# A change to a kernel

A Trainium2 kernel in raw Bass. Each change is traced through the code before it is run; then its result is given, and at the end why.

## The inputs

From the reference program:

~~~python
kernel_name = 'mk_cond_seq_d1_seqx_r4_7206e9'
~~~

The reference program's inputs, by name, type and shape:

~~~text
x: float32 [16, 256, 256]
cond_1024: float32 [16, 256]
L0_cond_W_ada: float32 [256, 256]
L0_cond_b_ada: float32 [256]
L0_cond_ln1_g: float32 [256]
L0_cond_ln1_b: float32 [256]
L0_cond_Wqkv: float32 [3072, 256]
L0_cond_qn_g: float32 [64]
L0_cond_qn_b: float32 [64]
L0_cond_kn_g: float32 [64]
L0_cond_kn_b: float32 [64]
L0_cond_Wout: float32 [256, 1024]
L0_cond_mlp_g: float32 [256]
L0_cond_mlp_b: float32 [256]
L0_cond_Wgate: float32 [8, 256]
L0_cond_fc1s: float32 [8, 1024, 256]
L0_cond_b1s: float32 [8, 1024]
L0_cond_fc2s: float32 [8, 256, 1024]
L0_cond_b2s: float32 [8, 256]
~~~

## The kernel

This version passes the check below. Parts that the changes do not touch are left out, as marked.

~~~python
import numpy as np
import concourse.bass as bass
from concourse import mybir
from contextlib import ExitStack
F32 = mybir.dt.float32
F32R = mybir.dt.float32r
BF16 = mybir.dt.bfloat16
I32 = mybir.dt.int32
U32 = mybir.dt.uint32
ALU = mybir.AluOpType
ACT = mybir.ActivationFunctionType
AX = mybir.AxisListType
P = 128
B, N, D = 16, 256, 256
H, HD = 16, 64
# ... lines 16 to 19 left out
TT = N // P
DC = D // P
HC = DD // P
UNITS = H // 2
GU = UNITS // 2
GW = GU * 2 * HD
# ... lines 26 to 40 left out
    cur, nxt, prv = 0 <= b < B, b + 1 < B, 1 <= b <= B
# ... lines 42 to 54 left out
        cur, nxt, prv = 0 <= b < B, b + 1 < B, 1 <= b <= B
        for hp, pos, name, who in batch_slots(b):
# ... lines 57 to 62 left out
        for hp, live in ((0, cur or b < 0), (4, nxt or prv)):
# ... lines 64 to 76 left out
def through(kind, b, key):
    if isinstance(b, int):
# ... lines 79 to 83 left out
def bank_free(b, key):
    bi = b if isinstance(b, int) else FIRST_LOOPED + 1
# ... lines 86 to 88 left out
    if isinstance(b, int):
# ... lines 90 to 94 left out
def slot_bank(b, key):
    return COUNTS["bank", b if isinstance(b, int) else FIRST_LOOPED, key]
def has_second(b):
    return not isinstance(b, int) or b + 2 < B
def xh_before(b, hp):
    if hp == 0:
        return 0
    return min(b + 2, B) if isinstance(b, int) else b + 2
# ... lines 103 to 106 left out
class Need:
    def __init__(self, eng):
        self.eng = eng
    def __call__(self, sem, count):
        if isinstance(count, int) and count <= 0:
            return
        self.eng.wait_ge(sem, count)
def over_batches(eng, batch):
    batch(-1, cur=False, nxt=True, prv=False)
    batch(0, cur=True, nxt=True, prv=False)
    batch(1, cur=True, nxt=True, prv=True)
    with eng.Fori(FIRST_LOOPED, LAST_LOOPED + 1) as b:
        batch(b, cur=True, nxt=True, prv=True)
# ... lines 120 to 126 stand in the diff
        def sb(name, shape, dt=F32):
            return place[0].enter_context(nc.sbuf_tensor(name, shape, dt))
        def ps(name, shape):
            return ctx.enter_context(nc.psum_tensor(name, shape, F32))
        def sem(name):
            return ctx.enter_context(nc.semaphore(name))
        rows_dram = nc.dram_tensor("rows_dram", [TOK, ROW], F32, kind="Internal").ap()
        NV = vecs.shape[1]
        NCON = consts.shape[1]
# ... lines 136 to 138 left out
        ident = con[:, 0:P]
# ... lines 140 to 150 left out
        NH = 4 * GU * 2
        tok = sb("tok", [P, TT, D])
        xh2 = sb("xh2", [P, TT, D])
# ... lines 154 to 167 left out
        wada_sb = sb("wada_sb", [P, DC, D])
        bias1 = sb("bias1", [P, DC, B])
        w_hi = sb("w_hi", [P, DC, 3 * H * HD], F32R)
        w_lo = sb("w_lo", [P, DC, 3 * H * HD], F32R)
        wo_sb = sb("wo_sb", [P, UNITS, D])
        wo_hi = sb("wo_hi", [P, UNITS, D], F32R)
        wo_lo = sb("wo_lo", [P, UNITS, D], F32R)
        wg_sb = sb("wg_sb", [P, DC, E])
        x_sb = sb("x_sb", [P, TT, D])
        xr_sb = sb("xr_sb", [P, TT, D])
        xh = sb("xh", [P, TT, D])
# ... lines 179 to 185 stand in the diff
        ssum = sb("ssum", [P, NH])
        V = [sb(f"V{i}", [P, TT, GW]) for i in range(2)]
        ones = sb("ones", [P, HD])
# ... lines 189 to 192 left out
        prob = [sb(f"prob{i}", [P, 2 * TT * N]) for i in range(2)]
# ... lines 194 to 230 left out
        W1, W2 = DC * DD, HC * D
# ... lines 232 to 235 left out
        w2_hi = [sb(f"w2_hi{i}", [P, HC, D], F32R) for i in range(2)]
        w2_lo = [sb(f"w2_lo{i}", [P, HC, D], F32R) for i in range(2)]
        b2_sb = sb("b2_sb", [P, E, D])
# ... lines 239 to 257 left out
        ysum = sb("ysum", [P, 2, D])
        yout = [sb(f"yout{i}", [P, KT, D]) for i in range(2)]
        pq = ps("pq", [P, 512])
        ch = [ps(f"ch{i}", [P, 512]) for i in range(2)]
        mx = ps("mx", [P, 1024])
        sc = ps("sc", [P, 1024])
# ... lines 264 to 270 stand in the diff
        xr_in = sem("xr_in")
        tok_out = sem("tok_out")
# ... lines 273 to 276 left out
        shift_done = sem("shift_done")
        bias1_ready = sem("bias1_ready")
# ... lines 279 to 286 stand in the diff
        hi_ready = sem("hi_ready")
        pre_scored = sem("pre_scored")
# ... lines 289 to 297 left out
        wo_ready = sem("wo_ready")
# ... lines 299 to 371 left out
        fc2_done = sem("fc2_done")
# ... lines 373 to 384 stand in the diff
            return nc.tensor.matmul(psum, l_hi, r_hi, start=False, stop=last)
        fc2_bank = (sc[:, 0:D], sc[:, 512:512 + D], av[:, 0:D], pq[:, 0:D])
# ... lines 387 to 394 left out
        def w_lo_wait(eng, layer, e):
            if isinstance(e, int) and e == 0:
# ... lines 397 to 399 left out
        def is_last(e):
            return isinstance(e, int) and e == E - 1
        def next_pair(pair, par):
            return pair + 1 if par else pair
# ... lines 404 to 407 left out
        def store_rows(sp, b):
            Need(sp)(xh2_ready, b)
            r = (rows_dram[bass.ds((b - 1) * N, N)] if not isinstance(b, int)
                 else rows_dram[(b - 1) * N:b * N])
            sp.dma_start(r[:, 0:D].rearrange("(t p) d -> p t d", p=P), xh2[:, :, :]).then_inc(row_out, 16)
        def phase23_sync(sp):
            need = Need(sp)
            sp.wait_ge(logits_ready, 1)
            sp.dma_start(b2_sb[:, :, :].rearrange("p e d -> p (e d)"),
                         b2s.rearrange("(o e) d -> o (e d)", o=1).to_broadcast([P, E * D])).then_inc(b2_in, 16)
            def load(e, par):
                src = experts[e] if isinstance(e, int) else experts[bass.ds(e, 1)].rearrange("o p n -> p (o n)")
                sp.dma_start(fcw[par][:, :], src[:, 0:W1 + W2]).then_inc(fc_in[par], 16)
            load(0, 0)
            load(1, 1)
            sp.dma_start(b1_sb[:, :, :], experts[:, :, W1 + W2:W1 + W2 + HC].rearrange("e p n -> p e n")).then_inc(b1_in, 16)
            sp.wait_ge(gates_ready, 1)
            sp.dma_start(rows_dram[:, D:ROW].rearrange("(t p) e -> p t e", p=P), gates[:, :, :]).then_inc(gates_out, 16)
            store_rows(sp, B)
            def expert(e, par):
                w_lo_wait(sp, 2, e)
# ... lines 429 to 431 left out
            with sp.Fori(1, E // 2 - 1) as i:
                expert(i * 2, 0)
                expert(i * 2 + 1, 1)
        def phase23_pool(pool, refine):
            refine(B - 1, 4, 1)
# ... lines 437 to 440 left out
            def gather(e):
# ... lines 442 to 444 left out
                for k in range(KT):
                    nc.gpsimd.indirect_dma_start(
                        out=got[par][:, k, :], out_offset=None, in_=rows_dram,
                        in_offset=bass.IndirectOffsetOnAxis(ap=index[:, e * KT + k:e * KT + k + 1].bitcast(U32), axis=0),
                        compute_op=ALU.bypass).then_inc(first_gathered[k] if isinstance(e, int) and e == 0 else gathered[par], 16)
            gather(0)
            gather(1)
            for e in range(E):
# ... lines 453 to 456 left out
                for k in range(KT):
                    pool.wait_ge(y_ready, e * KT + k + 1)
                    nc.gpsimd.indirect_dma_start(
# ... lines 460 to 462 left out
                        compute_op=ALU.add).then_inc(scattered, 16)
            pool.wait_ge(scattered, 16 * KT * E)
        def phase23_scalar(act, power_guess):
# ... lines 466 to 468 left out
            def split_w1(pair, par):
                act.wait_ge(fc_in[par], (pair + 1) * 16)
                nc.scalar.activation(flat(w1_hi), raw_w(par)[0], ACT.Copy).then_inc(w1_hi_ready, 1)
            def split_w2(par):
                nc.scalar.activation(flat(w2_hi[par]), raw_w(par)[1], ACT.Copy).then_inc(w2_hi_ready, 1)
# ... lines 474 to 487 left out
            nc.scalar.activation(gT_hi[:, 0, :], gT[:, 0, :], ACT.Copy).then_inc(first_hi_ready, 1)
# ... lines 489 to 501 left out
        def phase23_tensor(pe):
# ... lines 503 to 540 left out
            def expert(e, pair, par):
# ... lines 542 to 554 left out
                if not is_last(e):
                    pe.wait_ge(gathered[1 - par], (next_pair(pair, par) + 1 - par) * (16 * KT))
# ... lines 557 to 573 left out
        def phase23_vector(dve, chain, last_rows):
# ... lines 575 to 579 left out
            V_.tensor_tensor(gates[:, :, :], logit[:, :, :], top3, ALU.subtract).then_inc(logits_ready, 1)
# ... lines 581 to 583 left out
            V_.tensor_tensor(gates[:, :, :], gates[:, :, :], top3, ALU.mult).then_inc(gates_ready, 1)
# ... lines 585 to 634 left out
            V_.tensor_tensor(rank[:, :, :], rank_a[:, :, :], above[:, :, :], ALU.add).then_inc(rank_ready, 1)
# ... lines 636 to 652 left out
            V_.tensor_tensor(flat(w1_lo), w1, flat(w1_hi).bitcast(F32), ALU.subtract).then_inc(first_w1_lo_ready, 1)
            dve.wait_ge(w2_hi_ready, 1)
            V_.tensor_tensor(flat(w2_lo[0]), w2, flat(w2_hi[0]).bitcast(F32), ALU.subtract).then_inc(first_w2_lo_ready, 1)
# ... lines 656 to 669 left out
            def low_part(lo, full, hi, ready):
                V_.tensor_tensor(lo, full, hi.bitcast(F32), ALU.subtract).then_inc(ready, 1)
            dve.wait_ge(first_transposed, 1)
            V_.tensor_scalar(gT[:, 1, :], ch[1][:, :], vec[:, MLP_G + 1:MLP_G + 2], vec[:, MLP_B + 1:MLP_B + 2],
                             ALU.mult, ALU.add).then_inc(first_other_full, 1)
# ... lines 675 to 679 left out
            V_.tensor_tensor(gT_lo[:, 0, :], gT[:, 0, :], gT_hi[:, 0, :].bitcast(F32), ALU.subtract).then_inc(gT_lo_ready, 1)
            def expert(e, pair, par):
                if not (isinstance(e, int) and e == 0):
                    dve.wait_ge(g_transposed, e)
                column = (got[par][:, :, D + e] if isinstance(e, int)
                          else got[par][:, :, bass.ds(e + D, 1)].rearrange("p k o -> p (k o)"))
# ... lines 686 to 699 left out
                for k in range(KT):
                    dve.wait_ge(fc2_done, e * KT + k + 1)
                    if k == 0 and not (isinstance(e, int) and e < 2):
                        dve.wait_ge(scattered, (e - 1) * (16 * KT))
                    b2 = b2_sb[:, e, :] if isinstance(e, int) else flat(b2_sb)[:, bass.ds(e * D, D)]
                    w = row_w[:, par, k:k + 1]
                    V_.tensor_tensor(ysum[:, k % 2, :], fc2_bank[k], b2, ALU.add).then_inc(fc2_read, 1)
                    dve.wait_ge(fc2_read, e * KT + k + 1)
                    V_.tensor_scalar(yout[par][:, k, :], ysum[:, k % 2, :], w, None, ALU.mult).then_inc(y_ready, 1)
            over_experts(dve, expert)
        def times_rstd(par, c):
            r = rstd[par][:, c * 8:(c + 1) * 8].rearrange("p (h o) -> p h o", o=1).to_broadcast([P, 8, HD])
            return nc.vector.tensor_tensor(qn[par][:, c, :].rearrange("p (h d) -> p h d", d=HD),
                                     raw[:, c, :].rearrange("p (h d) -> p h d", d=HD), r, ALU.mult)
        def sync_batch(sp):
            need = Need(sp)
            def batch(b, cur, nxt, prv):
                if has_second(b):
                    need(xh_ready, b + 2)
                    sp.dma_start(x_sb[:, :, :], x[bass.ds(b + 2, 1)].rearrange("o (t p) d -> p (o t) d", p=P)
                                 if not isinstance(b, int) else x[b + 2].rearrange("(t p) d -> p t d", p=P)).then_inc(x_in, 16)
                if prv:
                    need(dve_read, through("dve", b, (0, 2)))
                    dst = (out[bass.ds(b - 1, 1)].rearrange("o (t p) d -> p (o t) d", p=P)
                           if not isinstance(b, int) else out[b - 1].rearrange("(t p) d -> p t d", p=P))
                    sp.dma_start(dst, tok[:, :, :]).then_inc(tok_out, 16)
                if cur:
                    src = (x[bass.ds(b, 1)].rearrange("o (t p) d -> p (o t) d", p=P)
                           if not isinstance(b, int) else x[b].rearrange("(t p) d -> p t d", p=P))
                    sp.dma_start(xr_sb[:, :, :], src).then_inc(xr_in, 16)
                if prv and not (isinstance(b, int) and b == B):
                    store_rows(sp, b)
            return batch
        @block.sync
# ... lines 734 to 749 stand in the diff
            phase23_sync(sp)
        @block.gpsimd
        def _(pool):
            need = Need(pool)
            def refine(b, hp, extra=0):
                count = through("newton", b, hp) + extra
                n = NH + 4
                dst, v, y, a = rstd[1 if hp == 0 else 0][:, 0:n], var[:, 0:n], guess[:, 0:n], na[:, 0:n]
                need(guess_ready, count)
                nc.gpsimd.tensor_tensor(a, y, y, ALU.mult).then_inc(pool_step, 1)
                need(pool_step, count * 3 - 2)
                nc.gpsimd.tensor_tensor(a, a, v, ALU.mult).then_inc(pool_step, 1)
                need(pool_step, count * 3 - 1)
                nc.gpsimd.tensor_tensor(a, three_halves[:, 0:n], a, ALU.subtract).then_inc(pool_step, 1)
                need(pool_step, count * 3)
                need(qn_ready, b * 2 + (0 if hp == 0 else 1))
                need(xh_ready, xh_before(b, hp))
                need(xh2_ready, rows_before(b, hp) + extra)
# ... lines 768 to 788 stand in the diff
                    par = (hp + 1) % 2
                    if (cur and hp > 0) or (hp == 0 and prv):
                        need(prob_ready, u)
# ... lines 792 to 797 stand in the diff
                        nc.gpsimd.tensor_tensor(qk_lo[par][:, :], qkT[par][:, :], qk_hi[par][:, :].bitcast(F32), ALU.subtract).then_inc(lo_ready, 1)
                    if (cur and hp > 1) or (hp == 0 and prv):
# ... lines 800 to 811 stand in the diff
        def _(act):
            need = Need(act)
# ... lines 814 to 820 left out
                nc.scalar.activation(guess[:, 0:n], log_var[:, 0:n], ACT.Exp, scale=-0.5).then_inc(guess_ready, 1)
            nc.scalar.preload_act_table_set("natural_log_exp_and_others")
# ... lines 823 to 836 stand in the diff
                name, t = CHUNKS[key]
                g = group_of(b, hp)
                need(slot_filled, through("slot", b, key))
                if name != "v":
                    c = 2 * t + pos
                    need(qn_ready, g)
                    nc.scalar.activation(raw[:, c, :], bank[:, :], ACT.Copy)
                    need(chunk_summed, through("chunk", b, key) - 2)
                    nc.scalar.activation(sq[c % 2][:, :], bank[:, :], ACT.Square).then_inc(act_read, 1)
                else:
                    need(attended, (g - 1) * GU)
                    nc.scalar.activation(V[1 if hp in ODD_STEPS else 0][:, t, :], bank[:, :], ACT.Copy).then_inc(act_read, 1)
            def batch(b, cur, nxt, prv):
                for hp in range(UNITS):
# ... lines 851 to 854 left out
                    if ahead:
# ... lines 856 to 860 left out
                                             bias=vec[:, BK:BK + 1], scale=vec[:, GK:GK + 1]).then_inc(qk_evacuated, 1)
# ... lines 862 to 871 stand in the diff
                        need(slot_filled, through("slot", b, (6, 0)))
                        nc.scalar.activation(tokT[:, :, :].rearrange("p c n -> p (c n)"),
                                             ch[slot_bank(b, (6, 0))][:, :], ACT.Copy).then_inc(act_read, 1)
# ... lines 875 to 880 left out
                    if cur:
                        need(scored, u + 1)
                        need(attended, u - 1)
                        nc.scalar.activation(prob[hp % 2][:, :], sc[:, :], ACT.Exp, scale=HD ** -0.5).then_inc(prob_ready, 1)
                    if (cur and hp > 0) or (hp == 0 and prv):
# ... lines 886 to 888 left out
                        nc.scalar.activation(o_hi[:, (hp - 1) % UNITS, :], oT[(hp - 1) % 2][:, :], ACT.Copy).then_inc(o_hi_ready, 1)
# ... lines 890 to 893 left out
                    if hp == 1 and nxt:
# ... lines 895 to 898 left out
                        for c in range(DC):
                            bias = (bias1[:, c, b + 1:b + 2] if isinstance(b, int) else bias1[:, c, bass.ds(b + 1, 1)])
# ... lines 901 to 906 left out
        def _(dve):
            need = Need(dve)
# ... lines 909 to 914 stand in the diff
                chain(nc.vector.reciprocal(sig[:, :, :], sig[:, :, :]))
                nc.vector.tensor_tensor(silu[:, :, :], sig[:, :, :], condT_sb[:, :, :], ALU.mult).then_inc(silu_ready, 1)
                dve.wait_ge(con_in, 16)
                nc.vector.tensor_scalar(neg_ident[:, :], ident, -1.0, None, ALU.mult).then_inc(consts_ready, 1)
                nc.vector.tensor_copy(same_b[:, :], same_expert).then_inc(consts_ready, 1)
            def shift():
                dve.wait_ge(shift_done, 1)
                for c in range(DC):
# ... lines 923 to 941 stand in the diff
                ins.then_inc(dve_step, 1)
# ... lines 943 to 948 left out
            def token_rows(b):
                need(rstd_ready, through("newton", b, 4))
                need(row_out, (b - 1) * 16)
                for t in range(TT):
                    ins = nc.vector.tensor_scalar(xh2[:, t, :], tok[:, t, :], mv[:, 2 + t, 0:1],
                                                  rstd[0][:, NH + 2 + t:NH + 3 + t], ALU.subtract, ALU.mult)
                ins.then_inc(xh2_ready, 1)
            def normalise(b, hp):
                g = b * 2 + (1 if hp == 0 else 2)
                need(rstd_ready, through("newton", b, hp))
                need(qk_transposed, (g - 1) * GU)
# ... lines 960 to 962 left out
            def input_rows(factors):
                for t in range(TT):
                    ins = nc.vector.tensor_scalar(xh[:, t, :], x_sb[:, t, :], mv[:, t, 0:1],
                                                  factors[:, NH + t:NH + t + 1], ALU.subtract, ALU.mult)
                ins.then_inc(xh_ready, 1)
            def last_stats():
                row_stats(tok, 2)
                nc.vector.tensor_scalar(var[:, NH + 2:NH + 4], mv[:, 2:4, 1], 0.5, 0.5 * EPS, ALU.mult, ALU.add).then_inc(var_ready, 1)
            def last_rows():
                need(row_out, (B - 1) * 16)
                need(rstd_ready, through("newton", B - 1, 4) + 1)
                for t in range(TT):
                    ins = nc.vector.tensor_scalar(xh2[:, t, :], tok[:, t, :], mv[:, 2 + t, 0:1],
                                                  rstd[0][:, NH + 2 + t:NH + 3 + t], ALU.subtract, ALU.mult)
                ins.then_inc(xh2_ready, 1)
            def head_sums(b, hp, pos):
                name, t = CHUNKS[hp, pos]
                c = 2 * t + pos
                need(act_read, through("act", b, (hp, pos)))
                nc.vector.tensor_reduce(ssum[:, c * 8:(c + 1) * 8],
                                        sq[c % 2][:, :].rearrange("p (h d) -> p h d", d=HD), AX.X, ALU.add).then_inc(chunk_summed, 1)
            need(x_in, 16)
            row_stats(x_sb, 0)
            nc.vector.tensor_scalar(var[:, NH:NH + 2], mv[:, 0:2, 1], 0.5, 0.5 * EPS, ALU.mult, ALU.add).then_inc(var_ready, 1)
            need(rstd_ready, 1)
            input_rows(rstd[1])
            def batch(b, cur, nxt, prv):
                last_entry = isinstance(b, int) and b == B
                for hp in range(UNITS):
                    u = b * UNITS + hp
                    if hp == 1 and prv:
# ... lines 994 to 997 left out
                        nc.vector.tensor_tensor(tok[:, :, :].rearrange("p t d -> p (t d)"), xr_sb[:, :, :].rearrange("p t d -> p (t d)"),
# ... lines 999 to 1015 stand in the diff
                        o = oT[(hp - 1) % 2]
                        nc.vector.tensor_tensor(av[:, N:2 * N], av[:, N:2 * N], rec[:, :], ALU.mult).then_inc(error_done, 1)
                        nc.vector.tensor_tensor(o_raw[:, :], av[:, 0:N], rec[:, :], ALU.mult).then_inc(rough_done, 1)
                        need(error_done, u)
                        need(rough_done, u)
                        nc.vector.scalar_tensor_tensor(o[:, :], av[:, N:2 * N], 2.0, o_raw[:, :], ALU.subtract, ALU.mult).then_inc(divided, 1)
# ... lines 1022 to 1026 left out
                    if hp == 6 and prv:
                        need(slot_filled, through("slot", b, (6, 1)))
                        dst = (logit[:, (b - 1) * TT:b * TT, :].rearrange("p t e -> p (t e)") if isinstance(b, int)
                               else logit[:, :, :].rearrange("p t e -> p (t e)")[:, bass.ds((b - 1) * TT * E, TT * E)])
                        nc.vector.tensor_copy(dst, ch[slot_bank(b, (6, 1))][:, 0:TT * E]).then_inc(dve_read, 1)
                    if (cur and nxt) or (cur and hp < UNITS - 1) or (nxt and hp == UNITS - 1):
                        need(pre_scored, u + 2)
                        need(scored, u)
                        nc.vector.tensor_reduce(m[(hp + 1) % 2][:, :], mx[:, :].rearrange("p (a j) -> p a j", a=4),
# ... lines 1036 to 1041 stand in the diff
                        token_rows(b)
                    if hp == 6 and has_second(b):
# ... lines 1044 to 1055 left out
                    if (hp == 0 and cur) or (hp == 4 and (nxt or prv) and not last_entry):
                        need(rstd_ready, through("newton", b, hp) - 1)
                        if hp == 4:
                            nc.vector.tensor_scalar(var[:, NH:NH + 4], mv[:, :, 1], 0.5, 0.5 * EPS, ALU.mult, ALU.add)
                        if cur if hp == 0 else nxt:
                            need(chunk_summed, through("chunk", b, (hp, 1)))
                        ins = nc.vector.tensor_scalar(var[:, 0:NH], ssum[:, :], 0.5 / HD, 0.5 * EPS, ALU.mult, ALU.add)
# ... lines 1063 to 1068 stand in the diff
                if not isinstance(b, int):
                    chain.base = (b - FIRST_LOOPED) * per
                batch(b, cur, nxt, prv)
                if not isinstance(b, int):
                    assert chain.n - before == per, chain.n - before
                    chain.base = per * (LAST_LOOPED - FIRST_LOOPED)
            over_batches(dve, counted)
            phase23_vector(dve, chain, last_rows)
# ... lines 1077 to 1082 stand in the diff
                for c in range(DC):
                    ins = nc.tensor.matmul(av[:, mc * B:(mc + 1) * B], wada_sb[:, c, mc * P:(mc + 1) * P], silu[:, c, :],
# ... lines 1085 to 1092 left out
            def chunk(b, hp, pos):
                bank = take_bank(b, (hp, pos))
                name, t = CHUNKS[hp, pos]
                if pos == 0:
# ... lines 1097 to 1107 stand in the diff
                                       w_hi[:, c, col:col + GW], w_lo[:, c, col:col + GW], c == 0, c == DC - 1)
                ins.then_inc(slot_filled, 1)
            def transposed(bank, rows):
                for c in range(DC):
                    for t in range(TT):
                        ins = nc.tensor.transpose(bank[:, c * N + t * P:c * N + (t + 1) * P], rows[:, t, c * P:(c + 1) * P], ident)
                ins.then_inc(slot_filled, 1)
            def batch(b, cur, nxt, prv):
                for hp in range(UNITS):
# ... lines 1117 to 1122 stand in the diff
                        need(qn_ready, b * 2 + (hp + 1) // GU + 1)
                        need(qk_evacuated, u + 1)
                        for c, at in ((0, 0), (2, 1), (1, 2), (3, 3)):
                            ins = nc.tensor.transpose(pq[:, at * P:(at + 1) * P], qn[gpar][:, c, i * P:(i + 1) * P], ident)
# ... lines 1127 to 1133 left out
                    if (cur and hp > 0) or (hp == 0 and prv):
                        need(prob_ready, u)
                        need(divided, u - 1)
                        i = (hp - 1) % GU
                        gpar = ((hp - 1) // GU) % 2
                        if i == 0:
                            need(act_read, through("act", b, (1, 1)) if hp == 5 else through("act", b, (0, 0)) - 1)
                            if isinstance(b, int) and b == 0:
                                need(ones_ready, 2)
                        for jt in range(TT):
                            for hh in range(2):
                                at = hh * TT * N + jt * N
                                nc.tensor.matmul(av[hh * HD:(hh + 1) * HD, 0:N], V[gpar][:, jt, i * P + hh * HD:i * P + (hh + 1) * HD],
                                                 prob[(hp - 1) % 2][:, at:at + N], start=(jt == 0), stop=(jt == TT - 1))
                        need(prob_summed, u)
                        for hh in range(2):
                            ins = nc.tensor.matmul(av[hh * HD:(hh + 1) * HD, N:2 * N], ones[:, :], prob_sum[(hp - 1) % 2][:, hh, :],
                                                   start=True, stop=True)
                        ins.then_inc(attended, 1)
                    if cur:
# ... lines 1154 to 1157 left out
                        for hh in range(2):
                            both = sc[:, hh * TT * N:(hh + 1) * TT * N].rearrange("p (j i n) -> p j i n", j=TT, i=TT)
                            for it in range(TT):
                                nc.tensor.matmul(both[:, :, it, :], m[par][:, hh * TT + it:hh * TT + it + 1].to_broadcast([P, P]),
                                                 neg_ident[:, :].rearrange("p (o n) -> p o n", o=1).to_broadcast([P, TT, P]),
                                                 start=(it == 0), stop=False)
                        for jt in range(TT):
                            keys = slice(N + jt * P, N + (jt + 1) * P)
                            for k_part, q_part in ((qk_lo, qk_hi), (qk_hi, qk_lo), (qk_hi, qk_hi)):
                                for hh in range(2):
                                    rows = slice(hh * HD, (hh + 1) * HD)
                                    at = hh * TT * N + jt * N
                                    ins = nc.tensor.matmul(sc[:, at:at + N], k_part[par][rows, keys], q_part[par][rows, 0:N], start=False,
                                                           stop=(k_part is qk_hi and q_part is qk_hi and jt == TT - 1))
                        ins.then_inc(scored, 1)
# ... lines 1173 to 1178 stand in the diff
                                at = (hh * TT + it) * N
                                ins = nc.tensor.matmul(mx[:, at:at + N], qk_hi[npar][rows, it * P:(it + 1) * P], qk_hi[npar][rows, N:2 * N],
# ... lines 1181 to 1196 left out
                    if hp == 0 and prv:
                        bank = take_bank(b, (0, 2))
                        need(o_split, u - 1)
                        if isinstance(b, int) and b == 1:
                            need(wo_ready, 2 * UNITS)
                        for t in range(TT):
                            for pair in range(UNITS):
                                if t == 0 and pair == UNITS - 1:
                                    need(o_split, u)
                                ins = three_passes(bank[:, t * D:(t + 1) * D], o_hi[:, pair, t * P:(t + 1) * P], o_lo[:, pair, t * P:(t + 1) * P],
                                                   wo_hi[:, pair, :], wo_lo[:, pair, :], pair == 0, pair == UNITS - 1)
# ... lines 1208 to 1210 left out
def kernel(**inputs):
    import concourse.bacc as bacc
    from concourse.bass_utils import run_bass_kernel_spmd
    a = {k.removeprefix("L0_cond_"): np.asarray(v) for k, v in inputs.items()}
    def by_partition(w):
        return np.ascontiguousarray(w.reshape(-1, P, w.shape[-1]).transpose(1, 0, 2))
    def columns(v):
        return v.reshape(-1, P).T
# ... lines 1219 to 1224 stand in the diff
    p = np.arange(P)
    same = (p[:, None] % E == p[None, :] % E)
    consts = np.concatenate([np.eye(P), same, same & (p[:, None] < p[None, :]),
                             np.broadcast_to(np.arange(32), (P, 32)), p[:, None],
                             p[:, None] % 8 == np.arange(8), p[:, None] // 8 == np.arange(4 * KT)], axis=1).astype(np.float32)
    arrays = {
        "x": a["x"],
# ... lines 1232 to 1238 stand in the diff
        "b2s": a["b2s"],
        "consts": consts,
# ... lines 1241 to 1243 left out
    out = nc.dram_tensor("out", (B, N, D), F32, kind="ExternalOutput").ap()
    build(nc, *aps, out)
    r = run_bass_kernel_spmd(nc, [arrays], core_ids=[0])
    return r.results[0]["out"]
~~~

## The check

Each version is built for the chip and then run in the instruction-level simulator with its race detector on. The run must end, and the outputs must be finite and agree with the reference within bounds. A version can fail by a data race, a semaphore race, a deadlock, NaN or inf, wrong values, a read of memory that it has not written, or a refusal by the build. The simulator fills memory that was never written with NaN and refuses most reads of bytes that still belong to an earlier tile.

## Change 1, to the kernel above

~~~diff
--- before.py
+++ after.py
@@ -120,7 +120,7 @@
     batch(B - 2, cur=True, nxt=True, prv=True)
     batch(B - 1, cur=True, nxt=False, prv=True)
     batch(B, cur=False, nxt=False, prv=True)
-def build(nc, x, condT, w_adaT, vecs, w_qkvT, w_outT, w_gateT, experts, b2s, consts, out):
+def build(nc, x, condT, w_adaT, vecs, w_qk, w_vT, w_outT, w_gateT, experts, b2s, consts, out):
     ctx = ExitStack()
     with ctx:
         place = [ctx]
@@ -179,7 +179,7 @@
         hT = sb("hT", [P, DC, N])
         hT_hi = sb("hT_hi", [P, DC, N], F32R)
         hT_lo = sb("hT_lo", [P, DC, N], F32R)
-        w_means = sb("w_means", [P, 4, 4 * GU])
+        centring = sb("centring", [P, P])
         raw = sb("raw", [P, 4, GW])
         sq = [sb(f"sq{i}", [P, GW]) for i in range(2)]
         qn = [sb(f"qn{i}", [P, 4, GW]) for i in range(2)]
@@ -264,7 +264,9 @@
         av = ps("av", [P, 512])
         con_in = sem("con_in")
         cond_in = sem("cond_in")
-        wqk_in = [[sem(f"wqk_in{g}{c}") for c in range(DC)] for g in range(2)]
+        wqk_in = [[sem(f"wqk_in{g}{a}") for a in range(2)] for g in range(2)]
+        centring_parts = sem("centring_parts")
+        centring_ready = sem("centring_ready")
         wv_in = sem("wv_in")
         wsmall_in = sem("wsmall_in")
         x_in = sem("x_in")
@@ -279,8 +281,8 @@
         w_centred = sem("w_centred")
         wqk_hi_ready = sem("wqk_hi_ready")
         wv_hi_ready = sem("wv_hi_ready")
-        w_lo_first_ready = sem("w_lo_first_ready")
-        w_lo_rest_ready = sem("w_lo_rest_ready")
+        wqk_lo_ready = sem("wqk_lo_ready")
+        wv_lo_ready = sem("wv_lo_ready")
         ones_ready = sem("ones_ready")
         qk_transposed = sem("qk_transposed")
         qk_evacuated = sem("qk_evacuated")
@@ -373,12 +375,14 @@
         fc2_read = sem("fc2_read")
         y_ready = sem("y_ready")
         block = ctx.enter_context(nc.Block())
-        def raw_qk(g, c):
-            return (prob[g][:, :] if c == 0 else qn[1][:, 2 * g:2 * g + 2, :].rearrange("p a n -> p (a n)")).rearrange("p (a n) -> p a n", a=2)
+        def raw_qk(g, a):
+            return prob[g][:, :] if a == 0 else qn[1][:, 2 * g:2 * g + 2, :].rearrange("p a n -> p (a n)")
+        def centred_qk(a, c):
+            return (mx, sc)[a][:, c * GW:(c + 1) * GW]
         def raw_v(c):
             return V[c][:, :, :].rearrange("p t n -> p (t n)")
-        def split_qk(w, g, c):
-            return w[:, c, 0:2 * H * HD].rearrange("p (a g n) -> p g a n", a=2, g=2)[:, g, :, :]
+        def split_qk(w, g, a, c):
+            return w[:, c, (2 * a + g) * GW:(2 * a + g + 1) * GW]
         def three_passes(psum, l_hi, l_lo, r_hi, r_lo, first, last):
             nc.tensor.matmul(psum, l_lo, r_hi, start=first, stop=False)
             nc.tensor.matmul(psum, l_hi, r_lo, start=False, stop=False)
@@ -734,16 +738,15 @@
         def _(sp):
             sp.dma_start(x_sb[:, :, :], x[0].rearrange("(t p) d -> p t d", p=P)).then_inc(x_in, 16)
             sp.dma_start(con[:, :], consts).then_inc(con_in, 16)
+            sp.dma_start(raw_qk(0, 0), w_qk[0]).then_inc(wqk_in[0][0], 16)
             sp.dma_start(condT_sb[:, :, :], condT).then_inc(cond_in, 16)
             sp.dma_start(wada_sb[:, :, :], w_adaT).then_inc(cond_in, 16)
             sp.dma_start(vec[:, :], vecs).then_inc(cond_in, 16)
-            for g in range(2):
-                for c in range(DC):
-                    src = w_qkvT[:, c, 0:2 * H * HD].rearrange("p (a g n) -> p g a n", a=2, g=2)[:, g, :, :]
-                    sp.dma_start(raw_qk(g, c), src).then_inc(wqk_in[g][c], 16)
-                if g == 0:
-                    for c in range(DC):
-                        sp.dma_start(raw_v(c), w_qkvT[:, c, 2 * H * HD:3 * H * HD]).then_inc(wv_in, 16)
+            sp.dma_start(raw_qk(0, 1), w_qk[1]).then_inc(wqk_in[0][1], 16)
+            for c in range(DC):
+                sp.dma_start(raw_v(c), w_vT[:, c, :]).then_inc(wv_in, 16)
+            for a in range(2):
+                sp.dma_start(raw_qk(1, a), w_qk[2 + a]).then_inc(wqk_in[1][a], 16)
             sp.dma_start(wo_sb[:, :, :], w_outT).then_inc(wsmall_in, 16)
             sp.dma_start(wg_sb[:, :, :], w_gateT).then_inc(wsmall_in, 16)
             over_batches(sp, sync_batch(sp))
@@ -768,21 +771,15 @@
                 nc.gpsimd.tensor_tensor(dst, a, y, ALU.mult).then_inc(rstd_ready, 1)
             nc.gpsimd.memset(three_halves[:, :], 1.5).then_inc(ones_ready, 1)
             need(ones_ready, 1)
+            need(centring_parts, 4)
+            pool.wait_ge(con_in, 16)
+            nc.gpsimd.tensor_tensor(centring[:, :], centring[:, :], ident, ALU.add).then_inc(centring_ready, 1)
             refine(-1, 0)
             nc.gpsimd.memset(ones[:, :], 1.0).then_inc(ones_ready, 1)
             for c in range(DC):
                 pool.wait_ge(wv_hi_ready, c + 1)
                 ins = nc.gpsimd.tensor_tensor(w_lo[:, c, 2 * H * HD:], raw_v(c), w_hi[:, c, 2 * H * HD:].bitcast(F32), ALU.subtract)
-                ins.then_inc(w_lo_rest_ready, 1)
-            for c in range(DC):
-                pool.wait_ge(wqk_hi_ready, DC + c + 1)
-                nc.gpsimd.tensor_tensor(split_qk(w_lo, 1, c), raw_qk(1, c), split_qk(w_hi, 1, c).bitcast(F32),
-                                        ALU.subtract).then_inc(w_lo_rest_ready, 1)
-            def split_wout(pair):
-                pool.wait_ge(wsmall_in, 32)
-                nc.gpsimd.tensor_copy(wo_hi[:, pair, :], wo_sb[:, pair, :]).then_inc(wo_ready, 1)
-                pool.wait_ge(wo_ready, 2 * pair + 1)
-                nc.gpsimd.tensor_tensor(wo_lo[:, pair, :], wo_sb[:, pair, :], wo_hi[:, pair, :].bitcast(F32), ALU.subtract).then_inc(wo_ready, 1)
+                ins.then_inc(wv_lo_ready, 1)
             def batch(b, cur, nxt, prv):
                 for hp in range(UNITS):
                     u = b * UNITS + hp
@@ -792,6 +789,8 @@
                         need(attended, u - 2)
                         pr = prob[(hp - 1) % 2][:, :].rearrange("p (h t n) -> p h t n", h=2, t=TT)
                         nc.gpsimd.tensor_tensor(prob_sum[(hp - 1) % 2][:, :, :], pr[:, :, 0, :], pr[:, :, 1, :], ALU.add).then_inc(prob_summed, 1)
+                    if isinstance(b, int) and b == 0 and hp == 1:
+                        refine(b, 0)
                     if (cur and nxt) or (cur and hp < UNITS - 1) or (nxt and hp == UNITS - 1):
                         need(hi_ready, u + 2)
                         need(scored, u)
@@ -800,12 +799,10 @@
                         for pair in ((hp - 2,) if hp else (UNITS - 2, UNITS - 1)):
                             need(o_hi_ready, u - 1 if pair != UNITS - 1 else u)
                             nc.gpsimd.tensor_tensor(o_lo[:, pair, :], oT[pair % 2][:, :], o_hi[:, pair, :].bitcast(F32), ALU.subtract).then_inc(o_split, 1)
-                    if hp == 0 and cur:
+                    if hp == 0 and cur and not (isinstance(b, int) and b == 0):
                         refine(b, 0)
                     if hp == 5 and (nxt or prv) and not (isinstance(b, int) and b == B):
                         refine(b, 4)
-                    if isinstance(b, int) and b == 0:
-                        split_wout(hp)
             over_batches(pool, batch)
             phase23_pool(pool, refine)
         @block.scalar
@@ -823,14 +820,14 @@
             power_guess(-1, 0)
             act.wait_ge(cond_in, 48)
             nc.scalar.activation(sig[:, :, :], condT_sb[:, :, :], ACT.Exp, scale=-1.0).then_inc(cond_exp_done, 1)
-            def weights_high(g):
+            def weights_high(g, a):
                 for c in range(DC):
-                    act.wait_ge(w_centred, DC * g + c + 1)
-                    nc.scalar.activation(split_qk(w_hi, g, c), raw_qk(g, c), ACT.Copy).then_inc(wqk_hi_ready, 1)
-                if g == 0:
-                    act.wait_ge(wv_in, DC * 16)
-                    for c in range(DC):
-                        nc.scalar.activation(w_hi[:, c, 2 * H * HD:], raw_v(c), ACT.Copy).then_inc(wv_hi_ready, 1)
+                    act.wait_ge(w_centred, (2 * g + a) * DC + c + 1)
+                    nc.scalar.activation(split_qk(w_hi, g, a, c), centred_qk(a, c), ACT.Copy).then_inc(wqk_hi_ready, 1)
+            def value_weights_high():
+                act.wait_ge(wv_in, DC * 16)
+                for c in range(DC):
+                    nc.scalar.activation(w_hi[:, c, 2 * H * HD:], raw_v(c), ACT.Copy).then_inc(wv_hi_ready, 1)
             def chunk(b, hp, pos):
                 key = (hp, pos)
                 bank = ch[slot_bank(b, key)]
@@ -862,10 +859,17 @@
                         need(scored, u)
                         need(qk_evacuated, u + 2)
                         nc.scalar.activation(qk_hi[par][:, :], qkT[par][:, :], ACT.Copy).then_inc(hi_ready, 1)
-                    if isinstance(b, int) and b < 0 and hp in (2, 5):
-                        weights_high(0 if hp == 2 else 1)
+                    if isinstance(b, int) and b < 0 and hp == 1:
+                        weights_high(0, 0)
+                    if isinstance(b, int) and b < 0 and hp == 2:
+                        weights_high(0, 1)
+                        value_weights_high()
+                    if isinstance(b, int) and b < 0 and hp == 5:
+                        weights_high(1, 0)
                     if hp == 5 and (nxt or prv) and not (isinstance(b, int) and b == B):
                         power_guess(b, 4)
+                    if isinstance(b, int) and b < 0 and hp == 5:
+                        weights_high(1, 1)
                     if live:
                         chunk(b, hp, 0)
                     if hp == 6 and prv:
@@ -909,6 +913,9 @@
             chain = Chain(dve, dve_step)
             nc.vector.memset(mv[:, :, :], 1.0)
             chain(nc.vector.memset(var[:, :], 1.0))
+            for r in range(2):
+                for c in range(2):
+                    nc.vector.memset(centring[r * HD:(r + 1) * HD, c * HD:(c + 1) * HD], -1.0 / HD if r == c else 0.0).then_inc(centring_parts, 1)
             def silu_of_condition():
                 dve.wait_ge(cond_exp_done, 1)
                 chain(nc.vector.tensor_scalar(sig[:, :, :], sig[:, :, :], 1.0, None, ALU.add))
@@ -923,19 +930,16 @@
                     ins = nc.vector.tensor_scalar(bias1[:, c, :], av[:, c * B:(c + 1) * B], vec[:, B_ADA + c:B_ADA + c + 1],
                                                   vec[:, LN1_B + c:LN1_B + c + 1], ALU.add, ALU.add)
                 ins.then_inc(bias1_ready, 1)
-            def centre(g, c):
-                w4 = raw_qk(g, c).rearrange("p a (h d) -> p (a h) d", d=HD)
-                means = w_means[:, 2 * g + c, :]
-                dve.wait_ge(wqk_in[g][c], 16)
-                chain(nc.vector.tensor_reduce(means, w4, AX.X, ALU.add))
-                chain(nc.vector.tensor_scalar(means, means, 1.0 / HD, None, ALU.mult))
-                nc.vector.tensor_tensor(w4, w4, means.rearrange("p (h o) -> p h o", o=1).to_broadcast([P, 2 * GU * 2, HD]),
-                                        ALU.subtract).then_inc(w_centred, 1)
-            def first_low_parts():
+            def low_parts(g, a):
                 for c in range(DC):
-                    dve.wait_ge(wqk_hi_ready, c + 1)
-                    nc.vector.tensor_tensor(split_qk(w_lo, 0, c), raw_qk(0, c), split_qk(w_hi, 0, c).bitcast(F32),
-                                            ALU.subtract).then_inc(w_lo_first_ready, 1)
+                    dve.wait_ge(wqk_hi_ready, (2 * g + a) * DC + c + 1)
+                    nc.vector.tensor_tensor(split_qk(w_lo, g, a, c), centred_qk(a, c), split_qk(w_hi, g, a, c).bitcast(F32),
+                                            ALU.subtract).then_inc(wqk_lo_ready, 1)
+            def split_wout(pair):
+                dve.wait_ge(wsmall_in, 32)
+                nc.vector.tensor_copy(wo_hi[:, pair, :], wo_sb[:, pair, :]).then_inc(wo_ready, 1)
+                dve.wait_ge(wo_ready, 2 * pair + 1)
+                nc.vector.tensor_tensor(wo_lo[:, pair, :], wo_sb[:, pair, :], wo_hi[:, pair, :].bitcast(F32), ALU.subtract).then_inc(wo_ready, 1)
             def row_stats(rows, at):
                 for t in range(TT):
                     ins = nc.vector.bn_stats(bn[:, at + t, :], rows[:, t, :])
@@ -999,17 +1003,14 @@
                                                 ch[slot_bank(b, (0, 2))][:, :], ALU.subtract).then_inc(dve_read, 1)
                     if isinstance(b, int) and b < 0 and hp == 2:
                         silu_of_condition()
-                        centre(0, 0)
+                        low_parts(0, 0)
                         shift()
-                        centre(0, 1)
                     if hp == 2 and nxt:
                         need(act_read, through("act", b, (1, 2)))
                         chain(nc.vector.tensor_copy(hT_hi[:, :, :], hT[:, :, :]))
                         nc.vector.tensor_tensor(hT_lo[:, :, :], hT[:, :, :], hT_hi[:, :, :].bitcast(F32), ALU.subtract).then_inc(hT_split, 1)
                     if isinstance(b, int) and b < 0 and hp == 2:
-                        first_low_parts()
-                    if isinstance(b, int) and b < 0 and hp in (3, 4):
-                        centre(1, hp - 3)
+                        low_parts(0, 1)
                     if (cur and hp > 0) or (hp == 0 and prv):
                         need(o_split, u - 2)
                         need(inverse_ready, u)
@@ -1036,6 +1037,9 @@
                                                 AX.X, ALU.max).then_inc(max_ready, 1)
                     if hp in (0, 3, 4, 7) and (cur if hp < 2 else nxt):
                         head_sums(b, hp, 1)
+                    if isinstance(b, int) and b < 0 and hp == 5:
+                        low_parts(1, 0)
+                        low_parts(1, 1)
                     if hp == 5 and nxt:
                         normalise(b, 4)
                     if hp == 6 and prv and not last_entry:
@@ -1063,6 +1067,8 @@
                         ins.then_inc(var_ready, 1)
                     if hp == 0 and cur:
                         normalise(b, 0)
+                    if isinstance(b, int) and b == 0:
+                        split_wout(hp)
             per = 5
             def counted(b, cur, nxt, prv):
                 before = chain.n
@@ -1077,6 +1083,16 @@
         @block.tensor
         def _(pe):
             need = Need(pe)
+            def centre_weights(g, a):
+                need(wqk_lo_ready, 4 * g - 2 + 2 * a if g else 0)
+                pe.wait_ge(wqk_in[g][a], 16)
+                for c in range(DC):
+                    for k in range(GU):
+                        ins = nc.tensor.matmul(centred_qk(a, c)[:, k * P:(k + 1) * P], raw_qk(g, a)[:, k * D + c * P:k * D + (c + 1) * P],
+                                               centring[:, :], start=True, stop=True)
+                    ins.then_inc(w_centred, 1)
+            pe.wait_ge(centring_ready, 1)
+            centre_weights(0, 0)
             pe.wait_ge(cond_in, 48)
             pe.wait_ge(silu_ready, 1)
             for mc in range(DC):
@@ -1097,11 +1113,13 @@
                     need(hT_split, b + 1 if hp < 2 else b + 2)
                 if isinstance(b, int) and b < 0 and pos == 0:
                     if hp == 3:
-                        need(w_lo_first_ready, DC)
+                        need(wqk_lo_ready, 2)
                     if hp == 5:
-                        need(w_lo_rest_ready, DC)
+                        need(wv_lo_ready, DC)
                     if hp == 7:
-                        need(w_lo_rest_ready, 2 * DC)
+                        need(wqk_lo_ready, 6)
+                if isinstance(b, int) and b < 0 and pos == 1 and name == "k":
+                    need(wqk_lo_ready, 4 if hp == 3 else 8)
                 col = "qkv".index(name) * H * HD + (GW if hp in ODD_STEPS else 0)
                 for c in range(DC):
                     ins = three_passes(bank[:, :], hT_hi[:, c, t * P:(t + 1) * P], hT_lo[:, c, t * P:(t + 1) * P],
@@ -1117,6 +1135,11 @@
                     u = b * UNITS + hp
                     ahead = (cur and nxt) or (cur and hp < UNITS - 1) or (nxt and hp == UNITS - 1)
                     npar = (hp + 1) % 2
+                    if isinstance(b, int) and b < 0 and hp == 2:
+                        centre_weights(0, 1)
+                    if isinstance(b, int) and b < 0 and hp == 5:
+                        centre_weights(1, 0)
+                        centre_weights(1, 1)
                     live = (hp, 0) in CHUNKS and (cur if hp < 2 else nxt)
                     if ahead:
                         gpar, i = ((hp + 1) // GU) % 2, (hp + 1) % GU
@@ -1173,6 +1196,8 @@
                     if ahead:
                         need(hi_ready, u + 2)
                         need(max_ready, u + 1)
+                        if isinstance(b, int) and b < 0:
+                            need(wqk_lo_ready, 8)
                         for it in range(TT):
                             for hh in range(2):
                                 rows = slice(hh * HD, (hh + 1) * HD)
@@ -1219,6 +1244,7 @@
     twice = lambda v: np.concatenate([v, v])[:, None]
     vecs = np.concatenate([columns(a["ln1_g"]), columns(a["ln1_b"]), columns(a["b_ada"]), columns(a["mlp_g"]), columns(a["mlp_b"]),
                            twice(a["qn_g"]), twice(a["qn_b"]), twice(a["kn_g"]), twice(a["kn_b"])], axis=1)
+    w_qk = np.ascontiguousarray(a["Wqkv"][:2 * H * HD].reshape(2, 2, GU, P, D).transpose(1, 0, 3, 2, 4)).reshape(4, P, GU * D)
     fc1 = a["fc1s"].transpose(0, 2, 1).reshape(E, DC, P, DD).transpose(0, 2, 1, 3).reshape(E, P, DC * DD)
     fc2 = a["fc2s"].transpose(0, 2, 1).reshape(E, HC, P, D).transpose(0, 2, 1, 3).reshape(E, P, HC * D)
     b1 = a["b1s"].reshape(E, HC, P).transpose(0, 2, 1)
@@ -1232,7 +1258,8 @@
         "condT": by_partition(a["cond_1024"].T),
         "w_adaT": by_partition(a["W_ada"].T),
         "vecs": np.ascontiguousarray(vecs),
-        "w_qkvT": by_partition(a["Wqkv"].T),
+        "w_qk": w_qk,
+        "w_vT": by_partition(a["Wqkv"][2 * H * HD:].T),
         "w_outT": by_partition(a["Wout"].T),
         "w_gateT": by_partition(a["Wgate"].T),
         "experts": np.ascontiguousarray(np.concatenate([fc1, fc2, b1], axis=2)),
~~~

### Trace

1. The diff in its order.
 - `build` takes `w_qk`, `w_vT` in place of `w_qkvT`. `w_means` goes; `centring` [128,128] comes.
 - Semaphores: `wqk_in[g][a]`, `centring_parts`, `centring_ready`, `wqk_lo_ready`, `wv_lo_ready`.
 - `raw_qk(g, a)` is a flat 1024-column view of `prob[g]` or of half of `qn[1]`. `centred_qk` is a PSUM half of `mx` or `sc`. `split_qk` takes `a`.
 - Sync: new load order and sources.
 - Pool: adds `ident` to `centring`, loses group 1's low parts and `split_wout`; `refine(0, 0)` moves to after the hp 1 sum.
 - Scalar: `weights_high(g, a)` at hp 1, 2, 5, 5 of batch -1, and `value_weights_high`.
 - Vector: four memsets, `low_parts` in place of `centre`, `split_wout` in batch 0.
 - Tensor: `centre_weights` before the condition matmuls and at hp 2 and 5 of batch -1; new waits in `chunk` and before the pre-score matmuls.
 - Host: arrays `w_qk` and `w_vT`.

2. Shapes. UNITS = 8, GU = 4, GW = 512, D = 256. `w_qk` reshapes 2048 rows to (a, g, 4, 128, 256), then transposes to (g, a, 128, 4, 256), so slab 2g+a is [128, 1024]. `prob[g]` is 2·2·256 = 1024 columns and `qn[1][:, 2g:2g+2, :]` is 2·512 = 1024. Stationary columns `k*D + c*P` give [feature, d]; the product with `centring` is [d, feature], at column `k*P`. `split_qk` writes at (2a+g)·512: q group 1 at 512, k group 0 at 1024. The layouts agree.

3. The centring matrix. Four memsets write 64×64 blocks, -1/64 on the diagonal blocks and 0 elsewhere, each incrementing `centring_parts`. Pool waits for 4 and for `con_in`, then adds `ident`. The tensor queue waits `centring_ready` 1. The block matrix is symmetric, and each byte has a writer before its first read.

4. PSUM. `mx` and `sc` each have 1024 fp32 columns, two banks, so each `c` has one bank of 512. Four matmuls write 128 disjoint columns each with `start=True`. Does a later start damage an earlier product? The Trainium skill's PSUM page says that the first-matmul flag clears status bits, not data. Nothing accumulates here, so the products stay.

5. Start-up cycle? The tensor queue runs `centre_weights(0, 0)`, giving `w_centred` = 2, before it waits for `silu_ready`. Scalar at hp 1 waits 1 and 2 and brings `wqk_hi_ready` to 2. Vector at hp 2 runs silu, then `low_parts(0, 0)` waits 1 and 2, then `shift()`. Vector's silu needs only `cond_exp_done` and its loads. No cycle arises here, and `wqk_lo_ready` reaches 2.

6. Second slab. At hp 2 the tensor queue writes `sc`, `w_centred` 3 and 4. Scalar `weights_high(0, 1)` waits 0+2+1 = 3 and 4, `wqk_hi_ready` = 4. Vector `low_parts(0, 1)` waits 3 and 4, `wqk_lo_ready` = 4. Group 1 reuse of `mx` waits 4·1-2+0 = 2 and reuse of `sc` waits 4. Both cover the last vector reads of the first contents; each low part itself follows scalar's read. Reuse is ordered.

7. Where can `wqk_lo_ready` pass 4? Only `low_parts(1, 0)` and `low_parts(1, 1)` raise it, under vector's `hp == 5`. They wait `wqk_hi_ready` 5 to 8, raised by scalar's `weights_high(1, ...)` under `hp == 5`. Those wait `w_centred` 5 to 8, raised by the tensor queue's `centre_weights(1, 0)` and `(1, 1)` under its own `hp == 5`. So nothing on any queue raises it past 4 until the tensor queue reaches hp 5 of batch -1.

8. Which waits stand before that? The new line is `if isinstance(b, int) and b < 0 and pos == 1 and name == "k": need(wqk_lo_ready, 4 if hp == 3 else 8)`. With hp 3 it asks 4, which is met. With hp 7 it asks 8, after hp 5. With hp 4 it also takes the `else` arm and asks 8. Is there a k chunk at (4, 1)?

9. The `CHUNKS` table is left out, but its uses are printed. Vector calls `head_sums(b, hp, 1)` for `hp in (0, 3, 4, 7)`, at hp 4 with `nxt`, which is true in batch -1. `head_sums` looks up `CHUNKS[hp, pos]` and reads `sq`, which scalar writes only where `name != "v"`. So (4, 1) is a q or k chunk, with c = 2·t+1, 1 or 3. The transposes `((0, 0), (2, 1), (1, 2), (3, 3))` send c 1 and 3 to pq columns 256 to 511, the half that becomes `N:2 * N`, used as keys (`keys = slice(N + jt * P, ...)`), with `GK` as a scale. Hence the chunk is k.

10. Is it issued on the tensor queue at hp 4? The call line is omitted. `live = (hp, 0) in CHUNKS and (cur if hp < 2 else nxt)` governs the printed step, and `chunk(b, hp, pos)` takes its bank by key (hp, pos). Vector at hp 4 needs `chunk_summed` through (4, 1) before its `var_ready`, and `normalise(b, 4)` stands at hp 5. All of group 0's q and k chunks must therefore be produced by step 4. Delaying (4, 1) past the group 1 centring would not help: vector would stop at its hp 4 `head_sums`, before its `low_parts` at hp 5.

11. The circle by hand: the tensor queue at hp 4 waits for 8 with the count at 4. Scalar cannot finish `chunk(-1, 4, 1)`, as `slot_filled` is missing, and does not reach `weights_high(1, 0)`. Vector waits at `act_read` for (4, 1). Pool's part gives no increment of this semaphore. Nothing moves.

12. The remaining places. `split_wout` in batch 0 gives 2 increments for each of 8 pairs, 16 in all, matching `need(wo_ready, 2 * UNITS)`. Value low parts raise `wv_lo_ready` to 2 for hp 5. `need(wqk_lo_ready, 8)` before the pre-score matmuls guards `mx` at hp 7, after hp 5. Chain steps removed from batch -1 do not affect the looped count of `per`. None of these fails earlier.

13. Weighing: shapes, centring and PSUM reuse close. The hp 4 arm of the k wait demands increments that only its own queue's later step can start. That holds on every schedule, so the forecast is a hang in batch -1, with the omitted `CHUNKS` lines as the small remaining doubt.

Verdict before the run: it deadlocks (chance of passing: 9 in 100).

### Result

The version deadlocked.

~~~text
DeadlockException: Deadlock detected!
simulate(): machine quiescent with 35 timeline(s) still parked — deadlock:
  core 0 I-190: parked on SemWait { wait: SyncWait { sync_type: semaphore, id: 145, ant_name: Some("guess_ready"), wait_mode: sem_ge_imm, wait_value: Some(2), wait_reg: None }, receive_overhead_ns: 35 }
  core 0 I-2443: parked on SemWait { wait: SyncWait { sync_type: semaphore, id: 140, ant_name: Some("act_read"), wait_mode: sem_ge_imm, wait_value: Some(5), wait_reg: None }, receive_overhead_ns: 7 }
[cut]
~~~

## Trying a fix

Steps 8 to 11 found this fault. The parked `act_read` wait for 5 is likely vector's `head_sums` for chunk (4, 1), and the `guess_ready` wait for 2 pool's `refine(-1, 4)`, behind scalar's stalled queue. Group 0's key chunks at hp 3 and hp 4 must both ask `wqk_lo_ready` 4.

~~~diff
--- before.py
+++ after.py
@@ -1120,5 +1120,5 @@
                         need(wqk_lo_ready, 6)
                 if isinstance(b, int) and b < 0 and pos == 1 and name == "k":
-                    need(wqk_lo_ready, 4 if hp == 3 else 8)
+                    need(wqk_lo_ready, 4 if hp < 5 else 8)
                 col = "qkv".index(name) * H * HD + (GW if hp in ODD_STEPS else 0)
                 for c in range(DC):
~~~

Count 4 covers both low parts of group 0's keys and is reached at hp 2, so the tensor queue gets past hp 4 and starts the group 1 centring. The hp 7 key chunk keeps its 8. Remaining risk is a fault behind the hang: the later `refine(0, 0)`, the centring order at hp 5, or a PSUM reuse. By the printed waits each of these closes, so passing is likely. Chance of passing: 86 in 100.

The patched version passed the check.

The pass confirms that the hp 4 arm was the fault and shows no second one behind it; the patched version was not run on a chip. The patch cures it and gives up nothing of the change. "must both ask `wqk_lo_ready` 4" is too strong: the wait at hp 3 on the same queue already covers hp 4, so 4 there adds no order. That (4, 1) is a key chunk was inferred, as the `CHUNKS` table is omitted; the pass bears it out, since without a key chunk below hp 5 other than at hp 3 the patch would change no wait.

## Why change 1 failed

The deciding rule is in the code: a wait that needs increments which only a later step of its own queue can start can never pass. Before the change, vector centred the weights, and the tensor queue waited on `w_lo_first_ready` and `w_lo_rest_ready`, whose increments needed no later step of that queue. A chip would hang too; the Trainium skill's "Debugging Trainium Hangs" lists unsatisfiable semaphore waits as a usual cause. Not run on a chip.

The trace in hindsight. The forecast was right, and for the real cause: steps 8, 9 and 11 decide it, and they hold. Steps 9 and 10 rested on the omitted `CHUNKS` table and the omitted call line, inferred from printed uses. The message fits vector stuck where step 11 put it and Pool held up behind scalar, though its printed part does not show the tensor queue's own wait. The patched version changes only the count asked at hp 4, so its pass ties the hang to that arm. It also supports step 12's finding of no second fault.

To carry over. When setup work is moved into a pipeline and a new wait picks its value by a two-way condition, list every step that reaches the `else` arm, and check that each awaited increment does not depend on a later step of the waiting queue.
